# Stage-1 start-up for the first batch: input loads, modulation rows and the hidden-state split spread over more engines, buffers and PSUM banks

A Trainium2 kernel in raw Bass, reviewed for correctness before it was run.

## The reference

~~~python
import numpy as np
import jax
import jax.numpy as jnp
def _softmax(x, axis=-1):
    return jax.nn.softmax(x, axis=axis)
def _gelu(x):
    return jax.nn.gelu(x, approximate=True)
def _silu(x):
    return jax.nn.silu(x)
def _sigmoid(x):
    return jax.nn.sigmoid(x)
def _layernorm(x, axis=-1, eps=1e-05):
    m = jnp.mean(x, axis=axis, keepdims=True)
    v = jnp.var(x, axis=axis, keepdims=True)
    return (x - m) / jnp.sqrt(v + eps)
def _scatter_add(tgt, idx, src, axis=0):
    return tgt.at[idx].add(src)
def _segment_sum(src, seg, n):
    return jax.ops.segment_sum(src, seg, n)
kernel_name = 'mk_adaln_d1_jaxref_r4_555c22'
def setup_inputs(seed: int=0):
    np.random.seed(seed)
    _w = jnp.asarray
    def _L0_attn_setup():
        import jax, jax.numpy as jnp
        import numpy as np
        N_HEADS = 16
        D_HEAD = 128
        D_MODEL = 512
        MAXLEN = 512
        key = jax.random.key(seed)
        ks = jax.random.split(key, 9)
        b, t = (2, 512)
        hd = N_HEADS * D_HEAD
        init = 0.02
        return {'x': jax.random.normal(ks[0], (b, t, D_MODEL), dtype=jnp.float32), 'Wq': jax.random.normal(ks[1], (D_MODEL, hd), dtype=jnp.float32) * init, 'bq': jnp.zeros((hd,), dtype=jnp.float32), 'Wk': jax.random.normal(ks[2], (D_MODEL, hd), dtype=jnp.float32) * init, 'bk': jnp.zeros((hd,), dtype=jnp.float32), 'Wv': jax.random.normal(ks[3], (D_MODEL, hd), dtype=jnp.float32) * init, 'bv': jnp.zeros((hd,), dtype=jnp.float32), 'Wo': jax.random.normal(ks[4], (hd, D_MODEL), dtype=jnp.float32) * init, 'bo': jnp.zeros((D_MODEL,), dtype=jnp.float32)}
    _L0_attn_in = _L0_attn_setup()
    def _L0_ffn_setup():
        import jax, jax.numpy as jnp
        import numpy as np
        B, S, H = (2, 256, 512)
        E, K, F = (8, 2, 352)
        N_SHARED = 2
        FS = F * N_SHARED
        ROUTED_SCALE = 1.0
        def _swiglu_mlp(x, wg, wu, wd):
            return jax.nn.silu(x @ wg.T) * (x @ wu.T) @ wd.T
        key = jax.random.key(seed)
        ks = jax.random.split(key, 8)
        def w(k, shape, fan_in):
            return jax.random.normal(k, shape, jnp.float32) * (1.0 / np.sqrt(fan_in))
        return {'hidden_states': jax.random.normal(ks[0], (B, S, H), jnp.float32), 'gate_weight': w(ks[1], (E, H), H), 'w_gate': w(ks[2], (E, F, H), H), 'w_up': w(ks[3], (E, F, H), H), 'w_down': w(ks[4], (E, H, F), F), 'sw_gate': w(ks[5], (FS, H), H), 'sw_up': w(ks[6], (FS, H), H), 'sw_down': w(ks[7], (H, FS), FS)}
    _L0_ffn_in = _L0_ffn_setup()
    _L0_c = _w((lambda *s: np.random.randn(*s).astype(np.float32) * 0.05)(4, 512))
    _L0_wmod = _w((lambda *s: np.random.randn(*s).astype(np.float32) * 0.05)(512, 6 * 512) * 512 ** (-0.5))
    _d = {'L0_attn_x': _L0_attn_in['x'], 'L0_attn_Wq': _L0_attn_in['Wq'], 'L0_attn_bq': _L0_attn_in['bq'], 'L0_attn_Wk': _L0_attn_in['Wk'], 'L0_attn_bk': _L0_attn_in['bk'], 'L0_attn_Wv': _L0_attn_in['Wv'], 'L0_attn_bv': _L0_attn_in['bv'], 'L0_attn_Wo': _L0_attn_in['Wo'], 'L0_attn_bo': _L0_attn_in['bo'], 'L0_ffn_gate_weight': _L0_ffn_in['gate_weight'], 'L0_ffn_w_gate': _L0_ffn_in['w_gate'], 'L0_ffn_w_up': _L0_ffn_in['w_up'], 'L0_ffn_w_down': _L0_ffn_in['w_down'], 'L0_ffn_sw_gate': _L0_ffn_in['sw_gate'], 'L0_ffn_sw_up': _L0_ffn_in['sw_up'], 'L0_ffn_sw_down': _L0_ffn_in['sw_down'], 'L0_c': _L0_c, 'L0_wmod': _L0_wmod}
    _x0 = _d['L0_attn_x']
    _d['L0_attn_x'] = jax.random.normal(jax.random.fold_in(jax.random.key(seed), 1), (4, 512, 512), dtype=_x0.dtype)
    del _x0
    return _d
def reference(L0_attn_x, L0_attn_Wq, L0_attn_bq, L0_attn_Wk, L0_attn_bk, L0_attn_Wv, L0_attn_bv, L0_attn_Wo, L0_attn_bo, L0_ffn_gate_weight, L0_ffn_w_gate, L0_ffn_w_up, L0_ffn_w_down, L0_ffn_sw_gate, L0_ffn_sw_up, L0_ffn_sw_down, L0_c, L0_wmod):
    def _L0_attn_ref(x, Wq, bq, Wk, bk, Wv, bv, Wo, bo):
        import jax, jax.numpy as jnp
        import numpy as np
        N_HEADS = 16
        D_HEAD = 128
        D_MODEL = 512
        MAXLEN = 512
        b, t, _ = x.shape
        h, dh = (N_HEADS, D_HEAD)
        scale = 1.0 / np.sqrt(dh).astype(np.float32)
        q = (x @ Wq + bq).reshape(b, h, t, dh)
        k = (x @ Wk + bk).reshape(b, t, h, dh).transpose(0, 2, 3, 1)
        v = (x @ Wv + bv).reshape(b, t, h, dh).transpose(0, 2, 1, 3)
        logits = jnp.einsum('bhtd,bhds->bhts', q, k) * scale
        mask = jnp.triu(jnp.full((t, t), -jnp.inf, dtype=x.dtype), k=1)
        weights = jax.nn.softmax(logits + mask, axis=-1)
        out = jnp.einsum('bhts,bhsd->bhtd', weights, v)
        out = out.transpose(0, 2, 1, 3).reshape(b, t, h * dh)
        return out @ Wo + bo
    def _L0_ffn_ref(hidden_states, gate_weight, w_gate, w_up, w_down, sw_gate, sw_up, sw_down):
        import jax, jax.numpy as jnp
        import numpy as np
        B, S, H = (2, 256, 512)
        E, K, F = (8, 2, 352)
        N_SHARED = 2
        FS = F * N_SHARED
        ROUTED_SCALE = 1.0
        def _swiglu_mlp(x, wg, wu, wd):
            return jax.nn.silu(x @ wg.T) * (x @ wu.T) @ wd.T
        b, s, h = hidden_states.shape
        x = hidden_states.reshape(-1, h)
        T = x.shape[0]
        logits = x.astype(jnp.float32) @ gate_weight.astype(jnp.float32).T
        scores = jax.nn.softmax(logits, axis=-1)
        topk_w, topk_idx = jax.lax.top_k(scores, K)
        topk_w = topk_w / (jnp.sum(topk_w, axis=-1, keepdims=True) + 1e-20)
        topk_w = topk_w * ROUTED_SCALE
        cw = jnp.zeros((T, E), jnp.float32).at[jnp.arange(T)[:, None], topk_idx].add(topk_w)
        g = jax.nn.silu(jnp.einsum('th,efh->tef', x, w_gate)) * jnp.einsum('th,efh->tef', x, w_up)
        expert_out = jnp.einsum('tef,ehf->teh', g, w_down)
        y = jnp.einsum('te,teh->th', cw, expert_out).reshape(b, s, h)
        y = y + _swiglu_mlp(x, sw_gate, sw_up, sw_down).reshape(b, s, h)
        return y
    x = L0_attn_x
    mod = (_silu(L0_c) @ L0_wmod).reshape(L0_c.shape[0], 6, 1, -1)
    sa, ca, ga, sb, cb, gb = (mod[:, 0], mod[:, 1], mod[:, 2], mod[:, 3], mod[:, 4], mod[:, 5])
    ga = (2 * (ga >= 0) - 1) * jnp.maximum(jnp.abs(ga), 0.25)
    gb = (2 * (gb >= 0) - 1) * jnp.maximum(jnp.abs(gb), 0.25)
    h = _layernorm(x, axis=-1) * (1 + ca) + sa
    x = x + ga * _L0_attn_ref(h, L0_attn_Wq, L0_attn_bq, L0_attn_Wk, L0_attn_bk, L0_attn_Wv, L0_attn_bv, L0_attn_Wo, L0_attn_bo)
    h = _layernorm(x, axis=-1) * (1 + cb) + sb
    x = x + gb * _L0_ffn_ref(h, L0_ffn_gate_weight, L0_ffn_w_gate, L0_ffn_w_up, L0_ffn_w_down, L0_ffn_sw_gate, L0_ffn_sw_up, L0_ffn_sw_down)
    return x
_drawn_inputs = setup_inputs
def setup_inputs(seed=0):
    import zlib
    import numpy as np
    out = dict(_drawn_inputs(seed))
    spreads = {'L0_attn_bq': (0.0, 0.8),
     'L0_attn_bk': (0.0, 0.8),
     'L0_attn_bv': (0.0, 0.309),
     'L0_attn_bo': (0.0, 0.29)}
    factors = {'L0_attn_Wq': 8.0, 'L0_attn_Wk': 8.0, 'L0_attn_Wv': 4.167}
    for name, (base, spread) in spreads.items():
        noise = np.random.default_rng([zlib.crc32(name.encode()), seed]).standard_normal(out[name].shape)
        drawn = base * np.exp(spread * noise) if base else spread * noise
        out[name] = jnp.asarray(drawn.astype(out[name].dtype))
    for name, factor in factors.items():
        out[name] = (out[name] * factor).astype(out[name].dtype)
    return out
~~~

## The kernel before

This version passed the check below.

Parts that the change does not touch are left out, as marked.

~~~python
from contextlib import ExitStack
import numpy as np
import concourse.bass as bass
from concourse import mybir
F32 = mybir.dt.float32
F32R = mybir.dt.float32r
I32 = mybir.dt.int32
U32 = mybir.dt.uint32
ALU = mybir.AluOpType
ACT = mybir.ActivationFunctionType
AX_X = mybir.AxisListType.X
P = 128
D = 512
DC = D // P
B = 4
T = 512
TT = T // P
NT = B * TT
N = B * T
H = 16
HP = H // 2
HD = H * P
NIT = HP * B
TRI = TT * (TT + 1) // 2 * P
E = 8
F = 352
FC = 3
FK = [P, P, F - 2 * P]
NX = E + 2
WG, WU, WD = 0, DC * F, 2 * DC * F
WE = 2 * DC * F + FC * D
NCH = 4 * NIT
CH = NX * WE // NCH
NSLOT = 2 * NT + E - 1
# ... lines 35 to 38 left out
NJ = Z0 + NB2
NOH = 40
WGA = F + E
WUA = DC * WGA
WDA = WUA + DC * F
W0 = WE + DC * E
W1 = 2 * W0
MOD_PIECES = {1: 2, 3: 3, 5: 4, 9: 5}
MOD_STORES = {3: 2, 5: 3, 7: 4, 11: 5}
SCALE = float(1.0 / np.sqrt(np.float32(P)))
MASKED = -(2.0 ** 100)
EPS = 1e-5
assert CH * NCH == NX * WE and NSLOT % 2 == 1 and R0 % 2 == 0 and NB1 % 2 == 0 and F == sum(FK)
GATHER = [t for k in range(NB1) for t in (NB1 + k, k)] + list(range(2 * NB1, NT))
TOKENS_AT = [NT + 2, NT + 3]
OUT_BANKS = [0, 1, 6, 7]
ROUTES = [slice(0, NT - TT), slice(NT - TT, NT)]
ROW_AT = [r * (r + 1) // 2 * P for r in range(TT)]
PT_GROUPS = [[(0, 0)], [(1, 0), (3, (TT - 1) * P)], [(2, 0)]]
PT_AT = [0, T, 2 * T]
S_PARTS = [(0, 1), (2,), (3,)]
PT_LEN = [T, T, 2 * P]
COEFS = [("iota", NT * E), ("keep", E * NT), ("edges", E * NT), ("one_e", E), ("tiles", NSLOT * E),
         ("parity", E), ("even", E), ("odd", E), ("next", E), ("load_0", E), ("load_1", E),
         ("lane", P), ("slot_tile", NOH), ("token", NT)]
COEF_AT = {name: sum(w for _, w in COEFS[:i]) for i, (name, _) in enumerate(COEFS)}
COEF_W = sum(w for _, w in COEFS)
def coefficients():
    e, t, j = np.arange(E), np.arange(NT), np.arange(NSLOT)
    rows = {
        "iota": np.tile(e - E, NT),
        "keep": np.tile(t > 0, E),
        "edges": np.tile(P * t, E),
# ... lines 72 to 87 left out
def adaln_layer(nc, x, wq, bq, wk, bk, wv, bv, wo, bo, gate_t, wexp, c_t, wmod, ident_in, causal_in,
                tri_in, coef_in, out):
    ctx = ExitStack()
    with ctx:
        def sem(name):
            return ctx.enter_context(nc.semaphore(name))
        def sbuf(scope, name, shape, dt=F32):
            return scope.enter_context(nc.sbuf_tensor(name, shape, dt))
        def dram(name, shape, dt=F32):
            return nc.dram_tensor(name, shape, dt, kind="Internal").ap()
# ... lines 98 to 103 left out
        bank = [ctx.enter_context(nc.psum_tensor(f"bank{i}", [P, T], F32)) for i in range(8)]
# ... lines 105 to 108 left out
        bv_c = sbuf(ctx, "bv_c", [P, H])
        modc = sbuf(ctx, "modc", [P, 2, DC, B])
        bo_b = sbuf(ctx, "bo_b", [P, D])
        acc = sbuf(ctx, "acc", [P, NT, D])
# ... lines 113 to 120 left out
        acc_cols = acc[:, :, :].rearrange("p t d -> p (t d)")
        stage = [acc_cols[:, s * DC * D:(s + 1) * DC * D].rearrange("p (c n) -> p c n", c=DC) for s in range(3)]
        x_in = acc_cols[:, 3 * DC * D:4 * DC * D].rearrange("p (i n) -> p i n", i=TT)
        s12 = ExitStack()
        h_hi = sbuf(s12, "h_hi", [P, B * DC, T], F32R)
        h_lo = sbuf(s12, "h_lo", [P, B * DC, T], F32R)
        wk_raw = sbuf(s12, "wk_raw", [P, DC, 2 * P])
        wv_raw = sbuf(s12, "wv_raw", [P, DC, 2 * P])
        wo_raw = sbuf(s12, "wo_raw", [P, 2, D])
        wk_hi = sbuf(s12, "wk_hi", [P, DC, 2 * P], F32R)
        wk_lo = sbuf(s12, "wk_lo", [P, DC, 2 * P], F32R)
        s1 = ExitStack()
        wq_hi = sbuf(s1, "wq_hi", [P, DC, HD], F32R)
        wq_lo = sbuf(s1, "wq_lo", [P, DC, HD], F32R)
        q_out = sbuf(s1, "q_out", [P, 4, T])
        h_full = sbuf(s1, "h_full", [P, 2, DC, P])
        c_in = sbuf(s1, "c_in", [P, DC, B])
        c_silu = sbuf(s1, "c_silu", [P, DC, B])
        mod_row = sbuf(s1, "mod_row", [B, 2, D])
        mod_a = sbuf(s1, "mod_a", [B, D])
        mod_s = sbuf(s1, "mod_s", [B, D])
        s1.close()
        s2 = ExitStack()
        wv_hi = sbuf(s2, "wv_hi", [P, DC, 2 * P], F32R)
        wv_lo = sbuf(s2, "wv_lo", [P, DC, 2 * P], F32R)
        k_hi = sbuf(s2, "k_hi", [P, 2, T], F32R)
        k_lo = sbuf(s2, "k_lo", [P, 2, T], F32R)
        q_hi = sbuf(s2, "q_hi", [P, 2, T], F32R)
        q_lo = sbuf(s2, "q_lo", [P, 2, T], F32R)
        q_raw = sbuf(s2, "q_raw", [P, H, 64])
        wo_hi = sbuf(s2, "wo_hi", [P, 2, D], F32R)
        wo_lo = sbuf(s2, "wo_lo", [P, 2, D], F32R)
        v_hi = sbuf(s2, "v_hi", [P, TT, 2 * P], F32R)
        v_lo = sbuf(s2, "v_lo", [P, TT, 2 * P], F32R)
        o_hi = sbuf(s2, "o_hi", [P, 2, T], F32R)
# ... lines 156 to 211 left out
        j_t = sbuf(s3, "j_t", [P, NSLOT, E])
        j_f = sbuf(s3, "j_f", [P, 6, NSLOT])
        tab = sbuf(s3, "tab", [P, 6, NSLOT], I32)
        s3.close()
        g_hi, g_lo = (w[:, 0:WUA].rearrange("p (c n) -> p c n", c=DC)[:, :, F:WGA] for w in (w_hi, w_lo))
        def cf(name, width, *dims):
            a = coef[:, COEF_AT[name]:COEF_AT[name] + width]
            return a.rearrange(*dims[0:1], **dims[1]) if dims else a
        const_ld = sem("const_ld")
        c_ld = sem("c_ld")
        stage_ld = [sem(f"stage_ld{s}") for s in range(3)]
        x_ld = sem("x_ld")
        silu_c = sem("silu_c")
        mod_full = sem("mod_full")
        mod_ev = sem("mod_ev")
        mod_st = [sem("mod_st0"), sem("mod_st1")]
        modt_full = sem("modt_full")
        modc_ok = sem("modc_ok")
        wq_hi_ok = sem("wq_hi_ok")
        wq_ok = sem("wq_ok")
        dchain = sem("dve_chain")
        mh_ok = sem("minus_half_ok")
        split_hi = sem("split_hi")
        ln_chain = sem("ln_chain")
        ln_var = sem("ln_var")
        ln_seed = sem("ln_seed")
        xn_ok = sem("xn_ok")
        tx_full = sem("tx_full")
        hf_ok = sem("h_full_ok")
        hhi_ok = sem("h_hi_ok")
        hlo_ok = sem("h_lo_ok")
        q_full = sem("q_full")
        q_ev = sem("q_ev")
# ... lines 245 to 335 left out
        def wait_apart(eng, *waits):
            waits = [(s, v if isinstance(v, int) else eng.to_reg(v)) for s, v in waits]
            eng.wait_ge(c_ld, 16)
            for s, v in waits:
                eng.wait_ge(s, v)
        def walk_steps(eng, step):
            step(0, 0, True, False)
            with eng.Fori(0, HP - 1) as p:
                for b in range(1, B):
                    step(p, b, False, False)
                step(p + 1, 0, False, False)
            for b in range(1, B):
                step(HP - 1, b, False, b == B - 1)
        x_t = x.rearrange("(t p) d -> p t d", p=P)
        wq_v = wq.rearrange("(c p) n -> p c n", p=P)
        wk_v = wk.rearrange("(c p) n -> p c n", p=P)
        wv_v = wv.rearrange("(c p) n -> p c n", p=P)
# ... lines 353 to 357 left out
        q_v = q_d.rearrange("b j p t -> p b j t")
        loads = [("mod", 0), ("mod", 1)] + [("wq", g) for g in range(4)] + [("mod", m) for m in range(2, 6)]
        load_at = {what: i for i, what in enumerate(loads)}
        def stage1_over(eng):
            eng.wait_ge(q_full, B * H)
            eng.wait_ge(hlo_ok, NT)
            for s in q_st:
                eng.wait_ge(s, 16 * B * H // 4)
            for s in mod_st:
                eng.wait_ge(s, 3 * 16)
        @block.sync
        def _(sp):
            sp.dma_start(c_in[:, :, :], c_t.rearrange("(c p) b -> p c b", p=P)).then_inc(c_ld, 16)
            sp.dma_start(x_in, x_t[:, 0:TT, :]).then_inc(x_ld, 16)
            for i, (kind, m) in enumerate(loads[:-1]):
                if i == 2:
                    sp.dma_start(ident[:, :], ident_in).then_inc(const_ld, 16)
                    sp.dma_start(causal[:, :], causal_in).then_inc(const_ld, 16)
                    sp.dma_start(bq_c[:, :], bq).then_inc(const_ld, 16)
                    sp.dma_start(bk_c[:, :], bk).then_inc(const_ld, 16)
                    sp.dma_start(bv_c[:, :], bv).then_inc(const_ld, 16)
                if i >= 3:
                    was, k = loads[i - 3]
                    if was == "mod":
                        sp.wait_ge(mod_full, k + 1)
                    else:
                        sp.wait_ge(wq_ok, k + 1)
                src = (wmod_v if kind == "mod" else wq_v)[:, :, m * D:(m + 1) * D]
                sp.dma_start(stage[i % 3], src).then_inc(stage_ld[i % 3], 16)
                if i == 5:
                    for r in range(2):
                        sp.wait_ge(mod_ev, r + 1)
                        sp.dma_start(mod_d[:, r * D:(r + 1) * D], mod_row[:, r, :]).then_inc(mod_st[r], 16)
            sp.dma_start(bo_b[:, :], bo.to_broadcast([P, D])).then_inc(bo_ld, 16)
            sp.dma_start(wk_raw[:, :, :], wk_v[:, :, 0:2 * P]).then_inc(wk_ld, 16)
            sp.dma_start(wv_raw[:, :, :], wv_v[:, :, 0:2 * P]).then_inc(wv_ld, 16)
            sp.dma_start(wo_raw[:, :, :], wo_v[:, 0:2, :]).then_inc(wo_ld, 16)
            def q_rows(b, more):
                if more:
                    sp.wait_ge(tx_full, b * TT + TT)
                    sp.dma_start(x_in, x_t[:, bass.ds((b + 1) * TT, TT), :]).then_inc(x_ld, 16)
                for j in range(H):
                    sp.wait_ge(q_ev, b * H + (j + 1))
                    sp.dma_start(q_v[:, bass.ds(b, 1), j, :], q_out[:, j % 4, :].unsqueeze(1))\
                      .then_inc(q_st[j % 4], 16)
                    if not more and j == 3:
                        sp.wait_ge(mod_full, 3)
                        i = len(loads) - 1
                        sp.dma_start(stage[i % 3], wmod_v[:, :, 5 * D:6 * D]).then_inc(stage_ld[i % 3], 16)
                    if not more and j in MOD_STORES:
                        store_mod(MOD_STORES[j])
            def store_mod(m):
                sp.wait_ge(mod_ev, m + 1)
                sp.dma_start(mod_d[:, m * D:(m + 1) * D], mod_row[:, m % 2, :]).then_inc(mod_st[m % 2], 16)
            with sp.Fori(0, B - 1) as b:
                q_rows(b, True)
            q_rows(B - 1, False)
            stage1_over(sp)
            def load_q(p, b):
# ... lines 417 to 424 left out
            def load_xr(b):
                if b:
                    sp.wait_ge(x1_ok, b)
                sp.dma_start(xr[:, :, :], x_t[:, b * TT:(b + 1) * TT, :]).then_inc(xr_ld, 16)
            def store_h2(b):
                sp.wait_ge(h2_ok, b * TT + TT)
                sp.dma_start(rows_t[:, b * TT:(b + 1) * TT, :], h2[:, :, :]).then_inc(h2_st, 16)
            def load_shared(k, at, end):
                src = slice(E * WE + at, E * WE + end)
                for w, wx_d in ((w_hi, wx_hi_d), (w_lo, wx_lo_d)):
# ... lines 435 to 437 left out
                    else:
                        to = slice(at + DC * E, end + DC * E)
                        sp.dma_start(w[:, to].bitcast(F32), wx_d[:, src]).then_inc(we_ld[k], 16)
            def step(p, b, first, last):
                n = p * B + b
# ... lines 443 to 478 left out
            for s in range(2):
                sp.wait_ge(mod_st[s], 3 * 16)
            walk_steps(sp, step)
            load_mods(3)
# ... lines 483 to 496 left out
            def routed(r, k):
# ... lines 498 to 501 left out
                for s in range(2):
                    with sp.If(load[s]):
                        sp.dma_start(w_hi[:, s * W1:s * W1 + WE].bitcast(F32), wx_hi_d[:, bass.ds(nxt * WE, WE)])\
                          .then_inc(w_ld[s], 16)
                        sp.dma_start(w_lo[:, s * W1:s * W1 + WE].bitcast(F32), wx_lo_d[:, bass.ds(nxt * WE, WE)])\
                          .then_inc(w_ld[s], 16)
                if not (isinstance(r, int) and r == 0):
                    store_y(r - 1, (k + 1) % 2)
            def store_y(r, s):
# ... lines 511 to 519 left out
            for i, t in enumerate(GATHER):
                sp.wait_ge(f_ok, i + 1)
                sp.dma_start(out_t[:, t, :], acc[:, t, :]).then_inc(out_st, 16)
            sp.wait_ge(out_st, 16 * NT)
        @block.gpsimd
        def _(pool):
            pool.memset(mh[:, :], -0.5).then_inc(mh_ok, 1)
            pool.wait_ge(mh_ok, 1)
            def seed(b):
                pool.wait_ge(ln_var, b + 1)
                pool.tensor_tensor(rs0[:, :], ve[:, :], mh[:, :], ALU.pow).then_inc(ln_seed, 1)
            seed(0)
            with pool.Fori(0, B - 1) as b:
                seed(b + 1)
            q_nat_hi = q_hi[:, :, :].rearrange("p h (r j) -> p h r j", j=H)
            q_nat_lo = q_lo[:, :, :].rearrange("p h (r j) -> p h r j", j=H)
            q_in = q_raw[:, :, :].rearrange("p j (h r) -> p h r j", h=2)
            def run(what, base):
                for k, (raw, hi, lo, waits, done) in enumerate(what):
                    wait_apart(pool, *waits)
                    pool.tensor_copy(hi, raw).then_inc(split_hi, 1)
                    pool.wait_ge(split_hi, base + (k + 1))
                    pool.tensor_tensor(lo, raw, hi.bitcast(F32), ALU.subtract).then_inc(done, 1)
            SPB = [7, 6, 7, 7]
            SPP = sum(SPB)
            def base_of(p, b):
                done = 3 + sum(SPB[:b])
                if isinstance(p, int) and p == HP - 1 and b == B - 1:
                    done -= 1
                return p * SPP + done
# ... lines 550 to 660 left out
            def weights_ready(r):
                loads = [pool.value_load(tab[0:1, 1 + s, bass.ds(r, 1)], min_val=32, max_val=32 * E)
                         for s in range(2)]
                own = [] if isinstance(r, int) and r == 0 else [(w_ready, r)]
                wait_apart(pool, (w_ld[0], loads[0]), (w_ld[1], loads[1]), *own)
                pool.memset(sign[:, :], 1.0).then_inc(w_ready, 1)
# ... lines 667 to 674 left out
            for i, t in enumerate(GATHER):
                if i >= TT:
                    pool.wait_ge(f_ok, i - TT + 1)
                for c, rows in enumerate((xr, h2)):
                    pool.indirect_dma_start(
                        out=rows[:, i % TT, :], out_offset=None, in_=y_d,
                        in_offset=bass.IndirectOffsetOnAxis(ap=pos_i[:, c, t:t + 1], axis=0),
                        bounds_check=NSLOT * P - 1, oob_is_err=True).then_inc(g_ld[i], 16)
        @block.scalar
        def _(act):
            act.wait_ge(c_ld, 16)
            act.activation(c_silu[:, :, :], c_in[:, :, :], ACT.Silu).then_inc(silu_c, 1)
            for g in range(4):
                i = load_at["wq", g]
                act.wait_ge(stage_ld[i % 3], 16 * (i // 3 + 1))
                act.activation(wq_hi[:, :, g * D:(g + 1) * D], stage[i % 3], ACT.Copy).then_inc(wq_hi_ok, 1)
                if g == 0:
                    for i in range(TT):
                        act.wait_ge(hf_ok, i + 1)
                        act.activation(h_hi[:, 0:DC, i * P:(i + 1) * P], h_full[:, i % 2], ACT.Copy)\
                           .then_inc(hhi_ok, 1)
            act.wait_ge(const_ld, 5 * 16)
            def q_rows(b, more, first):
                for j in range(H):
                    act.wait_ge(q_full, b * H + (j + 1))
                    if not (first and j < 4):
                        act.wait_ge(q_st[j % 4], b * (16 * H // 4) + 16 * (j // 4))
                    act.activation(q_out[:, j % 4, :], bank[j % 4][:, :], ACT.Identity,
                                   bias=bq_c[:, j:j + 1]).then_inc(q_ev, 1)
                    if more and j >= 11 and j < 15:
                        i = j - 11
                        wait_apart(act, (hf_ok, b * TT + (TT + i + 1)))
                        act.activation(h_hi[:, bass.ds((b + 1) * DC, DC), i * P:(i + 1) * P], h_full[:, i % 2],
                                       ACT.Copy).then_inc(hhi_ok, 1)
            q_rows(0, True, True)
            with act.Fori(1, B - 1) as b:
                q_rows(b, True, False)
            q_rows(B - 1, False, False)
            stage1_over(act)
            def k_part(p, n, h):
                wait_apart(act, (k_full, n * 2 + (h + 1)))
                act.activation(k_hi[:, h, :], bank[h][:, :], ACT.Identity,
                               bias=bk_c[:, bass.ds(p * 2 + h, 1)]).then_inc(k_hi_ok, 1)
            k_part(0, 0, 0)
            k_part(0, 0, 1)
            def bias_rows(b):
                act.activation(acc[:, b * TT:(b + 1) * TT, :], bo_b[:, :].unsqueeze(1).to_broadcast([P, TT, D]),
                               ACT.Copy).then_inc(acc_ok, 1)
            def step(p, b, first, last):
                n = p * B + b
                def exps(i):
# ... lines 726 to 729 left out
                    for r in rows:
                        at = ROW_AT[r] - ROW_AT[rows[0]]
                        ins = act.activation(prob[:, h, ROW_AT[r]:ROW_AT[r] + (r + 1) * P],
                                             bank[2 + i % 2][:, at:at + (r + 1) * P], ACT.Exp,
                                             bias=neg_max[:, h, r:r + 1], scale=SCALE,
                                             accum_out=row_sum[:, h, r:r + 1])
                    ins.then_inc(s_exp, 1)
# ... lines 737 to 743 left out
                def v_part(g):
# ... lines 745 to 747 left out
                    act.activation(v_hi[:, 2 * g:2 * g + 2, :], bank[g][:, :].rearrange("p (i n) -> p i n", i=2),
                                   ACT.Copy).then_inc(v_hi_ok, 1)
                def pt_part(h, g):
                    if g == 0 and not (first and h == 0):
                        act.wait_ge(o_full, n * 2 + h)
                    act.wait_ge(pt_full, n * 6 + (3 * h + g + 1))
                    act.activation(pt_hi[:, PT_AT[g]:PT_AT[g] + PT_LEN[g]], bank[4 + g % 2][:, 0:PT_LEN[g]],
                                   ACT.Copy).then_inc(pt_hi_ok, 1)
                def o_part(h):
                    free = [(wo_full, n * TT)] if h == 0 and not first else []
                    wait_apart(act, *free, (o_full, n * 2 + (h + 1)))
                    act.activation(o_hi[:, h, :], bank[6 + h][:, :], ACT.Identity,
                                   bias=bv_c[:, bass.ds(p * 2 + h, 1)]).then_inc(o_hi_ok, 1)
                pn = p if b < B - 1 else p + 1
                if first:
# ... lines 763 to 801 left out
            def xt_part(n, s):
                act.wait_ge(xt_full, n + 1)
                act.activation(xt_hi[:, s], bank[2][:, :].rearrange("p (c n) -> p c n", c=DC), ACT.Copy)\
                   .then_inc(xt_hi_ok, 1)
            def job(n, s, prev, nxt, tile=None, batch=None, route=False):
                act.wait_ge(gt_full, n + 1)
                if route:
                    act.activation(lg[:, bass.ds(n, 1), :], bank[0][:, F:WGA].unsqueeze(1), ACT.Copy).then_inc(lg_ok, 1)
                act.activation(gate_s[:, s, :], bank[0][:, 0:F], ACT.Silu).then_inc(silu_ok, 1)
                if prev:
# ... lines 812 to 816 left out
                if batch is not None:
                    wait_apart(act, (h2_st, batch * 16 + 16))
                if tile is not None:
                    load_xin(n + 3, 1 - s, tile)
# ... lines 821 to 827 left out
            def y_part(m, s):
                act.wait_ge(y_full, m + 1)
                if not (isinstance(m, int) and m < R0 + 2):
                    act.wait_ge(y_st[s], (m - (R0 + s)) * 8)
                act.activation(y_sb[:, s, :], bank[4 + s][:, :], ACT.Copy).then_inc(y_ev, 1)
            def weigh_first(i):
                act.wait_ge(g_ld[i], 32)
                act.activation(xr[:, i % TT, :], xr[:, i % TT, :], ACT.Copy,
                               scale=top_w[:, 0, GATHER[i]:GATHER[i] + 1]).then_inc(f_w1, 1)
            xt_part(0, 0)
            load_xin(2, 0, 2)
# ... lines 839 to 848 left out
            with act.Fori(1, B - 1) as b:
                quad0(b, False)
            job(NT - 4, 0, "shared", True, NT - 1, None, True)
            scores(0)
# ... lines 853 to 873 left out
        def _(pe):
            def mm3(dst, terms):
                k, last = 0, 3 * len(terms) - 1
                for sh, sl, mh_, ml in terms:
                    for a, m in ((sh, mh_), (sh, ml), (sl, mh_)):
                        ins = pe.matmul(dst, a, m, start=(k == 0), stop=(k == last))
                        k += 1
                return ins
            pe.wait_ge(silu_c, 1)
            def mod_piece(m):
                i = load_at["mod", m]
                pe.wait_ge(stage_ld[i % 3], 16 * (i // 3 + 1))
                if m >= 1:
                    pe.wait_ge(mod_ev, m)
                for c in range(DC):
                    ins = pe.matmul(bank[6][0:B, :], c_silu[:, c, :], stage[i % 3][:, c, :],
                                    start=(c == 0), stop=(c == DC - 1))
                ins.then_inc(mod_full, 1)
            def transposes(b, i):
                pe.wait_ge(xn_ok, b * TT + (i + 1))
                if not (isinstance(b, int) and b == 0 and i < 2):
                    pe.wait_ge(hf_ok, b * TT + (i - 1))
                for c in range(DC):
                    ins = pe.transpose(bank[4 + i % 2][:, c * P:(c + 1) * P], x_in[:, i, c * P:(c + 1) * P],
                                       ident[:, :])
                ins.then_inc(tx_full, 1)
            mod_piece(0)
            pe.wait_ge(const_ld, 5 * 16)
            transposes(0, 0)
            transposes(0, 1)
            mod_piece(1)
            for m in range(2):
                pe.wait_ge(mod_ev, m + 1)
                for c in range(DC):
                    ins = pe.transpose(bank[7][:, (m * DC + c) * B:(m * DC + c + 1) * B],
                                       mod_row[:, m, c * P:(c + 1) * P], ident[0:B, 0:B])
            ins.then_inc(modt_full, 1)
            for i in range(2, TT):
                transposes(0, i)
            def q_rows(b, more, first):
                def hidden(h, c):
                    return h[:, bass.ds(b * DC + c, 1), :].rearrange("p a t -> p (a t)")
                pe.wait_ge(hlo_ok, b * TT + TT)
                for j in range(H):
                    if first and j % 4 == 0:
                        pe.wait_ge(wq_ok, j // 4 + 1)
                    if not (first and j < 4):
                        pe.wait_ge(q_ev, b * H + (j - 3))
                    mm3(bank[j % 4][:, :],
                        [(wq_hi[:, c, j * P:(j + 1) * P], wq_lo[:, c, j * P:(j + 1) * P],
                          hidden(h_hi, c), hidden(h_lo, c)) for c in range(DC)]).then_inc(q_full, 1)
                    if more and j >= 10 and j < 14:
                        transposes(b + 1, j - 10)
                    if not more and j in MOD_PIECES:
                        mod_piece(MOD_PIECES[j])
            q_rows(0, True, True)
            with pe.Fori(1, B - 1) as b:
                q_rows(b, True, False)
            q_rows(B - 1, False, False)
            pe.wait_ge(q_ev, B * H)
            pe.wait_ge(mod_ev, 6)
            pe.wait_ge(hlo_ok, NT)
            def keys(n, pair, b, h, chunks):
                if chunks[0] == 0:
                    pe.wait_ge(wk_ok, pair + 1)
                    if not (isinstance(n, int) and n == 0):
                        pe.wait_ge(v_ok, n * 2 + (h - 1))
                for c in chunks:
                    for k, (a, m) in enumerate(((wk_hi, h_hi), (wk_hi, h_lo), (wk_lo, h_hi))):
                        ins = pe.matmul(bank[h][:, :], a[:, c, h * P:(h + 1) * P], m[:, b * DC + c, :],
                                        start=(c == 0 and k == 0), stop=(c == DC - 1 and k == 2))
# ... lines 945 to 948 left out
            def out_tile(m, pair, i, after):
# ... lines 950 to 952 left out
                if after:
                    pe.wait_ge(*after)
                mm3(bank[(OUT_BANKS if isinstance(m, int) and m == NIT - 1 else OUT_BANKS[0:2] * 2)[i]][:, :],
                    [(o_hi[:, h, i * P:(i + 1) * P], o_lo[:, h, i * P:(i + 1) * P],
                      wo_hi[:, h, :], wo_lo[:, h, :]) for h in range(2)]).then_inc(wo_full, 1)
# ... lines 958 to 1082 left out
            def down(m, s, wofs, free, at=WD):
# ... lines 1084 to 1086 left out
                mm3(bank[4 + s][:, :],
                    [(ht_hi[0:FK[f], f, :], ht_lo[0:FK[f], f, :], w_hi[0:FK[f], wcol(wofs, at + f * D, D)],
                      w_lo[0:FK[f], wcol(wofs, at + f * D, D)]) for f in range(FC)]).then_inc(y_full, 1)
            def job(n, s, wofs, prev_ofs, route=False, prev=True, nxt=True, free=None, up_ld=None, prev_at=WD,
                    gathered=False):
                half(n, s, wofs, 0, route)
# ... lines 1093 to 1151 left out
            def routed(j):
                for k in range(2):
# ... lines 1154 to 1157 left out
                    at = offset(r)
                    if isinstance(j, int) and j == 0:
                        prev_ofs, free = W1 if k == 0 else was, (y_gb, n - 2)
                    else:
                        prev_ofs = was if k == 1 else offset(r - 1)
                        free = (y_gb, R0) if isinstance(j, int) and j == 1 and k == 0 else (y_ev, r - 2)
                    pe.wait_ge(w_ready, r + 1)
                    job(n, k, at, prev_ofs, free=free, gathered=True)
# ... lines 1166 to 1176 left out
                job(n, n % 2, 0, 0, nxt=n + 1 < NJ, free=(y_ev, NSLOT + k - 2) if k < 3 else (y_gb, R0 + k - 2))
            turn_mid(NJ - 1, (NJ - 1) % 2)
            down(NJ - 1, (NJ - 1) % 2, 0, (y_gb, R0 + NB2 - 2))
        @block.vector
        def _(dve):
            dc = [0]
            def link(ins):
                dc[0] += 1
                ins.then_inc(dchain, 1)
                dve.wait_ge(dchain, dc[0])
            def mod_piece(m):
                dst = mod_row[:, m % 2, :]
                if m >= 2:
                    dve.wait_ge(mod_st[m % 2], 16 * (m // 2))
                dve.wait_ge(mod_full, m + 1)
                src = bank[6][0:B, :]
                if m in (1, 4):
                    dve.tensor_scalar(dst, src, 1.0, None, ALU.add).then_inc(mod_ev, 1)
                elif m in (0, 3):
                    dve.tensor_copy(dst, src).then_inc(mod_ev, 1)
                else:
                    link(dve.tensor_scalar(mod_a[:, :], src, -1.0, None, ALU.mult))
                    link(dve.tensor_tensor(mod_a[:, :], mod_a[:, :], src, ALU.max))
                    link(dve.tensor_scalar(mod_a[:, :], mod_a[:, :], 0.25, None, ALU.max))
                    link(dve.tensor_scalar(mod_s[:, :], src, 0.0, 2.0, ALU.is_ge, ALU.mult))
                    dve.scalar_tensor_tensor(out=dst, in0=mod_s[:, :], scalar=-1.0, in1=mod_a[:, :],
                                             op0=ALU.add, op1=ALU.mult).then_inc(mod_ev, 1)
            def norm_stats(b, base):
                wait_apart(dve, (x_ld, b * 16 + 16))
                k = [0]
                def chain(ins):
                    k[0] += 1
                    ins.then_inc(ln_chain, 1)
                    wait_apart(dve, (ln_chain, base + k[0]))
                for i in range(TT):
                    ins = dve.bn_stats(stat[:, i, :], x_in[:, i, :])
                chain(ins)
                for i in range(TT):
                    ins = dve.bn_aggr(mv[:, i, :], stat[:, i, :])
                chain(ins)
                dve.tensor_scalar(ve[:, :], mv[:, :, 1], EPS, None, ALU.add).then_inc(ln_var, 1)
                dve.wait_ge(ln_seed, b + 1)
                chain(dve.tensor_tensor(nt1[:, :], rs0[:, :], rs0[:, :], ALU.mult))
                chain(dve.tensor_tensor(nt2[:, :], nt1[:, :], ve[:, :], ALU.mult))
                chain(dve.tensor_scalar(nt1[:, :], nt2[:, :], -0.5, 1.5, ALU.mult, ALU.add))
                chain(dve.tensor_tensor(rstd[:, :], nt1[:, :], rs0[:, :], ALU.mult))
                for i in range(TT):
                    dve.tensor_scalar(x_in[:, i, :], x_in[:, i, :], mv[:, i, 0:1], rstd[:, i:i + 1],
                                      ALU.subtract, ALU.mult).then_inc(xn_ok, 1)
            LN_CHAIN = 6
            def modulate(b, i, first):
                dve.wait_ge(tx_full, b * TT + (i + 1))
                if not (first and i < 2):
                    dve.wait_ge(hlo_ok, b * TT + (i - 1))
                for c in range(DC):
                    ins = dve.tensor_scalar(h_full[:, i % 2, c, :], bank[4 + i % 2][:, c * P:(c + 1) * P],
                                            modc[:, 1, c, bass.ds(b, 1)], modc[:, 0, c, bass.ds(b, 1)],
                                            ALU.mult, ALU.add)
                ins.then_inc(hf_ok, 1)
            def h_low(b, i):
                dve.wait_ge(hhi_ok, b * TT + (i + 1))
                to = (slice(None), bass.ds(b * DC, DC), slice(i * P, (i + 1) * P))
                dve.tensor_tensor(h_lo[to], h_full[:, i % 2], h_hi[to].bitcast(F32), ALU.subtract)\
                    .then_inc(hlo_ok, 1)
            def wq_low(g):
                i = load_at["wq", g]
                dve.wait_ge(wq_hi_ok, g + 1)
                dve.tensor_tensor(wq_lo[:, :, g * D:(g + 1) * D], stage[i % 3],
                                  wq_hi[:, :, g * D:(g + 1) * D].bitcast(F32), ALU.subtract).then_inc(wq_ok, 1)
            norm_stats(0, 0)
            mod_piece(0)
            dve.wait_ge(const_ld, 5 * 16)
            mod_piece(1)
            wq_low(0)
            dve.wait_ge(modt_full, 1)
            dve.tensor_copy(modc[:, :, :, :].rearrange("p m c b -> p (m c b)"), bank[7][:, 0:2 * DC * B])\
                .then_inc(modc_ok, 1)
            dve.wait_ge(modc_ok, 1)
            for i in range(TT):
                modulate(0, i, True)
                if i:
                    h_low(0, i - 1)
            h_low(0, TT - 1)
            for g in range(1, 4):
                wq_low(g)
            def batch(b, first=False):
                norm_stats(b, b * LN_CHAIN)
                for i in range(TT):
                    modulate(b, i, False)
                    if i:
                        h_low(b, i - 1)
                h_low(b, TT - 1)
            with dve.Fori(1, B) as b:
                batch(b)
            for m in range(2, 6):
                mod_piece(m)
            stage1_over(dve)
            def low(dst, src, hi, bias, done):
                if bias is None:
                    dve.tensor_tensor(dst, src, hi.bitcast(F32), ALU.subtract).then_inc(done, 1)
                else:
                    dve.scalar_tensor_tensor(out=dst, in0=src, scalar=bias, in1=hi.bitcast(F32),
                                             op0=ALU.add, op1=ALU.subtract).then_inc(done, 1)
            def k_part(p, n, h):
                dve.wait_ge(k_hi_ok, n * 2 + (h + 1))
# ... lines 1282 to 1284 left out
            dve.wait_ge(wv_hi_ok, 1)
            dve.tensor_tensor(wv_lo[:, :, :], wv_raw[:, :, :], wv_hi[:, :, :].bitcast(F32), ALU.subtract)\
               .then_inc(wv_ok, 1)
            k_part(0, 0, 0)
            k_part(0, 0, 1)
            def step(p, b, first, last):
# ... lines 1291 to 1311 left out
                def invert(i):
                    h, rows = i // 3, S_PARTS[i % 3]
                    dve.wait_ge(s_exp, n * 6 + (i + 1))
                    cols = slice(rows[0], rows[-1] + 1)
                    dve.reciprocal(row_inv[:, h, cols], row_sum[:, h, cols]).then_inc(inv_ok, 1)
                def v_part(g):
                    dve.wait_ge(v_hi_ok, n * 2 + (g + 1))
# ... lines 1319 to 1415 left out
            def c_rows(b, t):
                dve.scalar_tensor_tensor(out=h2[:, t, :], in0=acc[:, b * TT + t, :], scalar=mv[:, t, 0:1],
                                         in1=mods[:, b, 2, :], op0=ALU.subtract, op1=ALU.mult).then_inc(c_xn, 1)
                dve.wait_ge(c_xn, b * TT + (t + 1))
                dve.scalar_tensor_tensor(out=h2[:, t, :], in0=h2[:, t, :], scalar=rstd[:, t:t + 1],
                                         in1=mods[:, b, 1, :], op0=ALU.mult, op1=ALU.add).then_inc(h2_ok, 1)
            C_CHAIN = 5
# ... lines 1423 to 1495 left out
            def less_max(tiles):
                dve.wait_ge(lg_ok, tiles.stop)
                link(dve.tensor_reduce(r1[:, 0, tiles], lg[:, tiles, :], AX_X, ALU.max))
                dve.tensor_tensor(ra[:, tiles, :], lg[:, tiles, :], bt(r1[:, 0, tiles], tiles),
                                  ALU.subtract).then_inc(rt_sub, 1)
            def softmax(k):
                tiles = ROUTES[k]
# ... lines 1503 to 1674 left out
def kernel(**inputs):
# ... lines 1676 to 1695 left out
    args = {k: nc.dram_tensor(k, v.shape, mybir.dt.from_np(v.dtype), kind="ExternalInput").ap()
            for k, v in arrays.items()}
    out = nc.dram_tensor("out", (N, D), F32, kind="ExternalOutput").ap()
# ... lines 1699 to 1702 left out
~~~

## The change

The change shortens the path to the first Q projection. The first batch of `x` arrives as four tile loads with their own semaphores, ScalarE evacuates the first two modulation rows, and GpSimd makes the high half of the first `Wq` block. Batch 0 gets four separate transpose banks and four hidden buffers (two in `h_full`, two borrowed from `q_out`), so ScalarE and VectorE can modulate tiles side by side without waiting on a two-deep ring. The `1 +` of the scale row moves into the copy that fills `modc`.

~~~diff
--- before.py
+++ after.py
@@ -139,8 +139,9 @@
         mod_row = sbuf(s1, "mod_row", [B, 2, D])
         mod_a = sbuf(s1, "mod_a", [B, D])
         mod_s = sbuf(s1, "mod_s", [B, D])
         s1.close()
+        h0 = [h_full[:, 0], h_full[:, 1]] + [q_out[:, k, :].rearrange("p (c n) -> p c n", c=DC) for k in (2, 3)]
         s2 = ExitStack()
         wv_hi = sbuf(s2, "wv_hi", [P, DC, 2 * P], F32R)
         wv_lo = sbuf(s2, "wv_lo", [P, DC, 2 * P], F32R)
         k_hi = sbuf(s2, "k_hi", [P, 2, T], F32R)
@@ -220,8 +221,11 @@
         const_ld = sem("const_ld")
         c_ld = sem("c_ld")
         stage_ld = [sem(f"stage_ld{s}") for s in range(3)]
         x_ld = sem("x_ld")
+        x0_ld = [sem(f"x0_ld{i}") for i in range(TT)]
+        wq0_hi_ok = sem("wq0_hi_ok")
+        h0_ok = sem("h0_full_ok")
         silu_c = sem("silu_c")
         mod_full = sem("mod_full")
         mod_ev = sem("mod_ev")
         mod_st = [sem("mod_st0"), sem("mod_st1")]
@@ -367,10 +371,12 @@
                 eng.wait_ge(s, 3 * 16)
         @block.sync
         def _(sp):
             sp.dma_start(c_in[:, :, :], c_t.rearrange("(c p) b -> p c b", p=P)).then_inc(c_ld, 16)
-            sp.dma_start(x_in, x_t[:, 0:TT, :]).then_inc(x_ld, 16)
             for i, (kind, m) in enumerate(loads[:-1]):
+                if i == 1:
+                    for t in range(TT):
+                        sp.dma_start(x_in[:, t, :], x_t[:, t, :]).then_inc(x0_ld[t], 16)
                 if i == 2:
                     sp.dma_start(ident[:, :], ident_in).then_inc(const_ld, 16)
                     sp.dma_start(causal[:, :], causal_in).then_inc(const_ld, 16)
                     sp.dma_start(bq_c[:, :], bq).then_inc(const_ld, 16)
@@ -528,8 +534,11 @@
             def seed(b):
                 pool.wait_ge(ln_var, b + 1)
                 pool.tensor_tensor(rs0[:, :], ve[:, :], mh[:, :], ALU.pow).then_inc(ln_seed, 1)
             seed(0)
+            i = load_at["wq", 0]
+            pool.wait_ge(stage_ld[i % 3], 16 * (i // 3 + 1))
+            pool.tensor_copy(wq_hi[:, :, 0:D], stage[i % 3]).then_inc(wq0_hi_ok, 1)
             with pool.Fori(0, B - 1) as b:
                 seed(b + 1)
             q_nat_hi = q_hi[:, :, :].rearrange("p h (r j) -> p h r j", j=H)
             q_nat_lo = q_lo[:, :, :].rearrange("p h (r j) -> p h r j", j=H)
@@ -683,17 +692,35 @@
         @block.scalar
         def _(act):
             act.wait_ge(c_ld, 16)
             act.activation(c_silu[:, :, :], c_in[:, :, :], ACT.Silu).then_inc(silu_c, 1)
-            for g in range(4):
+            for m in range(2):
+                act.wait_ge(mod_full, m + 1)
+                act.activation(mod_row[:, m, :], bank[6][0:B, :], ACT.Copy).then_inc(mod_ev, 1)
+            def hidden0(i):
+                act.wait_ge(modc_ok, 2)
+                act.wait_ge(tx_full, i + 1)
+                for c in range(DC):
+                    ins = act.activation(h0[i][:, c, :], bank[2 + i][:, c * P:(c + 1) * P], ACT.Identity,
+                                         bias=modc[:, 0, c, 0:1], scale=modc[:, 1, c, 0:1])
+                ins.then_inc(hf_ok, 2 if i == TT - 1 else 1)
+            def high0(i):
+                if i == 0:
+                    act.wait_ge(h0_ok, 1)
+                else:
+                    act.wait_ge(hf_ok, TT if i == TT - 1 else i)
+                act.activation(h_hi[:, 0:DC, i * P:(i + 1) * P], h0[i], ACT.Copy).then_inc(hhi_ok, 1)
+            hidden0(1)
+            high0(0)
+            hidden0(2)
+            high0(1)
+            hidden0(3)
+            high0(2)
+            high0(3)
+            for g in range(1, 4):
                 i = load_at["wq", g]
                 act.wait_ge(stage_ld[i % 3], 16 * (i // 3 + 1))
                 act.activation(wq_hi[:, :, g * D:(g + 1) * D], stage[i % 3], ACT.Copy).then_inc(wq_hi_ok, 1)
-                if g == 0:
-                    for i in range(TT):
-                        act.wait_ge(hf_ok, i + 1)
-                        act.activation(h_hi[:, 0:DC, i * P:(i + 1) * P], h_full[:, i % 2], ACT.Copy)\
-                           .then_inc(hhi_ok, 1)
             act.wait_ge(const_ld, 5 * 16)
             def q_rows(b, more, first):
                 for j in range(H):
                     act.wait_ge(q_full, b * H + (j + 1))
@@ -890,26 +917,26 @@
                                     start=(c == 0), stop=(c == DC - 1))
                 ins.then_inc(mod_full, 1)
             def transposes(b, i):
                 pe.wait_ge(xn_ok, b * TT + (i + 1))
-                if not (isinstance(b, int) and b == 0 and i < 2):
+                if not (isinstance(b, int) and b == 0):
                     pe.wait_ge(hf_ok, b * TT + (i - 1))
                 for c in range(DC):
-                    ins = pe.transpose(bank[4 + i % 2][:, c * P:(c + 1) * P], x_in[:, i, c * P:(c + 1) * P],
+                    dst = bank[2 + i if isinstance(b, int) and b == 0 else 4 + i % 2]
+                    ins = pe.transpose(dst[:, c * P:(c + 1) * P], x_in[:, i, c * P:(c + 1) * P],
                                        ident[:, :])
                 ins.then_inc(tx_full, 1)
             mod_piece(0)
+            mod_piece(1)
             pe.wait_ge(const_ld, 5 * 16)
             transposes(0, 0)
-            transposes(0, 1)
-            mod_piece(1)
             for m in range(2):
                 pe.wait_ge(mod_ev, m + 1)
                 for c in range(DC):
                     ins = pe.transpose(bank[7][:, (m * DC + c) * B:(m * DC + c + 1) * B],
                                        mod_row[:, m, c * P:(c + 1) * P], ident[0:B, 0:B])
             ins.then_inc(modt_full, 1)
-            for i in range(2, TT):
+            for i in range(1, TT):
                 transposes(0, i)
             def q_rows(b, more, first):
                 def hidden(h, c):
                     return h[:, bass.ds(b * DC + c, 1), :].rearrange("p a t -> p (a t)")
@@ -1185,15 +1212,14 @@
                 ins.then_inc(dchain, 1)
                 dve.wait_ge(dchain, dc[0])
             def mod_piece(m):
                 dst = mod_row[:, m % 2, :]
-                if m >= 2:
-                    dve.wait_ge(mod_st[m % 2], 16 * (m // 2))
+                dve.wait_ge(mod_st[m % 2], 16 * (m // 2))
                 dve.wait_ge(mod_full, m + 1)
                 src = bank[6][0:B, :]
-                if m in (1, 4):
+                if m == 4:
                     dve.tensor_scalar(dst, src, 1.0, None, ALU.add).then_inc(mod_ev, 1)
-                elif m in (0, 3):
+                elif m == 3:
                     dve.tensor_copy(dst, src).then_inc(mod_ev, 1)
                 else:
                     link(dve.tensor_scalar(mod_a[:, :], src, -1.0, None, ALU.mult))
                     link(dve.tensor_tensor(mod_a[:, :], mod_a[:, :], src, ALU.max))
@@ -1201,15 +1227,18 @@
                     link(dve.tensor_scalar(mod_s[:, :], src, 0.0, 2.0, ALU.is_ge, ALU.mult))
                     dve.scalar_tensor_tensor(out=dst, in0=mod_s[:, :], scalar=-1.0, in1=mod_a[:, :],
                                              op0=ALU.add, op1=ALU.mult).then_inc(mod_ev, 1)
             def norm_stats(b, base):
-                wait_apart(dve, (x_ld, b * 16 + 16))
                 k = [0]
                 def chain(ins):
                     k[0] += 1
                     ins.then_inc(ln_chain, 1)
                     wait_apart(dve, (ln_chain, base + k[0]))
+                if not isinstance(b, int):
+                    wait_apart(dve, (x_ld, b * 16))
                 for i in range(TT):
+                    if isinstance(b, int):
+                        dve.wait_ge(x0_ld[i], 16)
                     ins = dve.bn_stats(stat[:, i, :], x_in[:, i, :])
                 chain(ins)
                 for i in range(TT):
                     ins = dve.bn_aggr(mv[:, i, :], stat[:, i, :])
@@ -1223,12 +1252,11 @@
                 for i in range(TT):
                     dve.tensor_scalar(x_in[:, i, :], x_in[:, i, :], mv[:, i, 0:1], rstd[:, i:i + 1],
                                       ALU.subtract, ALU.mult).then_inc(xn_ok, 1)
             LN_CHAIN = 6
-            def modulate(b, i, first):
+            def modulate(b, i):
                 dve.wait_ge(tx_full, b * TT + (i + 1))
-                if not (first and i < 2):
-                    dve.wait_ge(hlo_ok, b * TT + (i - 1))
+                dve.wait_ge(hlo_ok, b * TT + (i - 1))
                 for c in range(DC):
                     ins = dve.tensor_scalar(h_full[:, i % 2, c, :], bank[4 + i % 2][:, c * P:(c + 1) * P],
                                             modc[:, 1, c, bass.ds(b, 1)], modc[:, 0, c, bass.ds(b, 1)],
                                             ALU.mult, ALU.add)
@@ -1239,31 +1267,37 @@
                 dve.tensor_tensor(h_lo[to], h_full[:, i % 2], h_hi[to].bitcast(F32), ALU.subtract)\
                     .then_inc(hlo_ok, 1)
             def wq_low(g):
                 i = load_at["wq", g]
-                dve.wait_ge(wq_hi_ok, g + 1)
+                dve.wait_ge(wq_hi_ok, g)
                 dve.tensor_tensor(wq_lo[:, :, g * D:(g + 1) * D], stage[i % 3],
                                   wq_hi[:, :, g * D:(g + 1) * D].bitcast(F32), ALU.subtract).then_inc(wq_ok, 1)
             norm_stats(0, 0)
-            mod_piece(0)
-            dve.wait_ge(const_ld, 5 * 16)
-            mod_piece(1)
-            wq_low(0)
             dve.wait_ge(modt_full, 1)
-            dve.tensor_copy(modc[:, :, :, :].rearrange("p m c b -> p (m c b)"), bank[7][:, 0:2 * DC * B])\
-                .then_inc(modc_ok, 1)
-            dve.wait_ge(modc_ok, 1)
+            cols = modc[:, :, :, :].rearrange("p m c b -> p m (c b)")
+            for m in range(2):
+                dve.tensor_scalar(cols[:, m, :], bank[7][:, m * DC * B:(m + 1) * DC * B], float(m), None,
+                                  ALU.add).then_inc(modc_ok, 1)
+            dve.wait_ge(modc_ok, 2)
+            dve.wait_ge(tx_full, 1)
+            for c in range(DC):
+                ins = dve.tensor_scalar(h0[0][:, c, :], bank[2][:, c * P:(c + 1) * P],
+                                        modc[:, 1, c, 0:1], modc[:, 0, c, 0:1], ALU.mult, ALU.add)
+            ins.then_inc(h0_ok, 1)
+            i = load_at["wq", 0]
+            dve.wait_ge(wq0_hi_ok, 1)
+            dve.tensor_tensor(wq_lo[:, :, 0:D], stage[i % 3], wq_hi[:, :, 0:D].bitcast(F32),
+                              ALU.subtract).then_inc(wq_ok, 1)
             for i in range(TT):
-                modulate(0, i, True)
-                if i:
-                    h_low(0, i - 1)
-            h_low(0, TT - 1)
+                dve.wait_ge(hhi_ok, i + 1)
+                to = (slice(None), slice(0, DC), slice(i * P, (i + 1) * P))
+                dve.tensor_tensor(h_lo[to], h0[i], h_hi[to].bitcast(F32), ALU.subtract).then_inc(hlo_ok, 1)
             for g in range(1, 4):
                 wq_low(g)
-            def batch(b, first=False):
+            def batch(b):
                 norm_stats(b, b * LN_CHAIN)
                 for i in range(TT):
-                    modulate(b, i, False)
+                    modulate(b, i)
                     if i:
                         h_low(b, i - 1)
                 h_low(b, TT - 1)
             with dve.Fori(1, B) as b:
~~~

## The check

The check is the build for the chip, then a run in the instruction-level simulator with its race detector on. The run must end, and the outputs must be finite and agree with the reference within bounds. The ways it can end:

A. it passes
B. a data race: two accesses to the same memory (SBUF, PSUM or DRAM) that nothing orders, a PSUM bank conflict among them
C. a semaphore race: a wait that different increments can meet, or an increment or clear that is not ordered with a wait and can change what the wait sees
D. deadlock or hang: instructions wait on each other for ever, whether the build finds the cycle, the simulator stops, or the run times out
E. NaN or inf turns up in an output or on the way
F. wrong values: finite, but they differ from the reference by more than the check allows
G. a read of memory that was never written or still holds another tile's data, or an access out of bounds
H. the build refuses the kernel: no space, an operand or instruction that the hardware rules do not allow, or a check of the builder such as low-precision accumulation
I. the chip stops the program with an error

## The review, before the run

**Shared `hf_ok`, now raised by two engines.** ScalarE raises it by 1, 1 and 2 (`2 if i == TT - 1 else 1`), so it reads 1, 2, 4.
- `high0(1)`, `high0(2)` and `high0(3)` wait for 1, 2 and 4, each the count of its own tile.
- PE `transposes(1, 0)` waits for 3, which only the step to 4 meets. `transposes(1, 1)` waits for 4.
- VectorE's first increment (to 5) follows `hhi_ok >= 4` and `tx_full >= 5`, so it cannot satisfy any ScalarE or PE wait aimed at batch 0.
- Later batches still start from 4.

**PSUM banks in batch 0.** Tiles 0 to 3 use banks 2 to 5.
- Bank 2 is read by VectorE after `tx_full >= 1`. Banks 3 to 5 are read by ScalarE after `tx_full >= i + 1`.
- Q matmuls reuse banks 2 and 3 only after `pe.wait_ge(hlo_ok, b * TT + TT)`, which follows every evacuation.
- Batch 1 reuses bank 4 after `hf_ok >= 3` and bank 5 after `hf_ok >= 4`.
- Bank 6 alternates between PE and ScalarE through `mod_full` and `mod_ev`. Bank 7 is read after `modt_full`.

**`h0[2]` and `h0[3]` inside `q_out`.** ScalarE overwrites `q_out[:, 2]` at `j == 2` with no `q_st` wait. That write needs `q_full >= 3`, and PE began only after `hlo_ok >= 4`. The low-half reads on VectorE and the high-half reads on ScalarE are therefore finished. The rearrange gives [128, 4, 128], which matches `h_hi[:, 0:DC, ...]`.

**`h_full` reuse by batch 1.** `modulate(1, 0)` waits for `hlo_ok >= 3` and `modulate(1, 1)` for 4. Tiles 0 and 1 are read out by then.

**`stage[2]` and `wq_hi[:, :, 0:D]`.** GpSimd waits for `stage_ld[2] >= 16`. VectorE waits for `wq0_hi_ok` before `wq_lo`, and SP refills the slot after `wq_ok >= 1`. `wq_hi_ok` now counts 1 to 3, and `dve.wait_ge(wq_hi_ok, g)` matches for g = 1 to 3. `wq_ok` still totals 4.

**`x_in`.** Each `bn_stats` of batch 0 waits for its own `x0_ld[i]`. `x_ld` now counts only batches 1 to 3, and `b * 16` asks for 16, 32 and 48. SP reloads after `tx_full >= 4`.

**`mod_row` and `mod_d`.** Row 1 reaches `mod_d` without the `+ 1`. The later visible reader, `c_rows`, multiplies by `mods[:, b, 2, :]` and adds `mods[:, b, 1, :]`. That fits slots starting at piece 2 (ga, sb, 1 + cb), not pieces 0 and 1. `modc` gets its one from `float(m)`. VectorE pieces 2 to 5 wait for `mod_st` at 16, 16, 32, 32, which SP supplies. `mod_ev` passes from ScalarE to VectorE only after PE has waited for 2 and after SP's own two waits.

**Removed `const_ld` wait on VectorE.** PE waits for `const_ld` at 80 before its first transpose, and VectorE then waits for `tx_full`. The order survives transitively.

**Deadlock.** VectorE normalises without needing PE. PE finishes both modulation pieces with ScalarE, transposes tile 0, then makes `modc`'s source. GpSimd's copy waits only for seed 0 and an SP load that has no earlier blocking wait. No cycle appears.

**Numerics.** `Identity` with per-partition scale and bias computes the same affine form; it may differ in the last rounding. The high/low split is the same arithmetic. A router tie flip is very unlikely.

**Least trusted place.** The compute increment of 2 on `hf_ok` deserves the least trust. The Trainium skill's overview states that compute semaphores step by 1, and no other visible compute instruction uses another step. If the builder enforced this it would refuse the kernel, but `then_inc` takes an amount and the counts work. Six more semaphores and the unseen readers of `mod_d` are smaller doubts.

A 84%, B 4%, C 3%, D 1%, E 1%, F 3%, G 1%, H 3%, I 0%

Forecast: A

## The result

The version passed the check. It also gave the right result on a Trainium2 chip.

## Which parts matter

Each of these was run through the same check:

- the change without its part at lines 371 to 687 (from `sp.dma_start(x_in, x_t[:, 0:TT, :]).then_inc(x_ld, 16)`) of the kernel before: deadlocked ("DeadlockException: Deadlock detected! / simulate(): machine quiescent with 28 timeline(s) still parked — deadlock: /   core 0 I-1040: parked on SemWait { wait: SyncWait { sync_type: semaphore, id: 125, ant_name: Some("ln_var"), wait_mode: sem_ge_imm, wait_value: Some(1), wait_reg: None }, receive_overhead_ns: 35 }")
- the change without its part at lines 1227 to 1265 (from `def modulate(b, i, first):`) of the kernel before: failed with a data race ("PsumBankConflict: PSUM bank conflict (core 0): DVE READ(bank6) and the earlier Activation READ(bank6) both use PSUM bank 6, partitions 0-31, and nothing orders them: the earlier instruction is Activation instruction #2 and engine DVE is only synchronized with Activation instructions through #1. Two engines may not access one 2048-byte PSUM bank within the same 32-partition quadrant at the same time, reads included and whether or not their bytes overlap (here partitions 0-3 on Activation and 0-3 on DVE): the bank is one single-ported RAM per partition and")

## Why

The check passed, and the chip gave the right result. The orders below are read from the code, except where a run is named.

**The input load and its waiters.** SP loads each tile of batch 0 with `.then_inc(x0_ld[t], 16)`. VectorE waits `dve.wait_ge(x0_ld[i], 16)` before each `bn_stats`. `x_ld` now counts only batches 1 to 3, and `wait_apart(dve, (x_ld, b * 16))` asks for 16, 32 and 48.

The run without lines 371 to 687 shows the pairing. There SP raises `x_ld` once and never `x0_ld`. In code order VectorE waits on `x0_ld[0]` first and raises `ln_var` only afterwards. GpSimd's `seed(0)` waits for that `ln_var`, and the tool reports a waiter on `ln_var >= 1`. VectorE's own park is inferred. The same range holds GpSimd's copy and ScalarE's start, so the run does not test those separately.

**Bank 6.** ScalarE now evacuates pieces 0 and 1 after `act.wait_ge(mod_full, m + 1)`. VectorE must therefore no longer read them. Its pieces 2 to 5 come later, and the chain that orders them is ScalarE's `mod_ev`, PE's `pe.wait_ge(mod_ev, m)`, the next `mod_full`, then VectorE.

The run that restores lines 1227 to 1265 brings back VectorE's `mod_piece(0)` beside ScalarE's evacuation. Both then wait for the same `mod_full` value, and nothing stands between the two reads. The tool reports a bank 6 conflict between VectorE and Activation. Two reads are enough.

**`hf_ok`.** VectorE makes tile 0 and signals `h0_ok`. ScalarE makes tiles 1 to 3 and raises `hf_ok` to 1, 2 and 4, through `2 if i == TT - 1 else 1`. Batch 0 thus ends at 4, the base that the waits with `b * TT` expect.

With a last step of 1, `high0(3)` would wait for 4 at a count of 3. The next raise is VectorE's `modulate(1, 0)`, which stands after a wait for `hhi_ok` at 4. `high0(3)` itself supplies that fourth `hhi_ok`, so neither engine could move (not run). The pass shows that a compute step of 2 builds and simulates here.

**Borrowed memory.** `h0[2]` and `h0[3]` lie in `q_out` slots 2 and 3. ScalarE's first Q write into slot 2 needs `q_full` at 3. PE starts Q only after `pe.wait_ge(hlo_ok, b * TT + TT)`, so all four hidden tiles have been read by then. The same wait protects banks 2 and 3, which hold transposes first and Q later. Without it a Q matmul could overwrite the unread transpose in bank 3 (not run).

Banks 4 and 5 are reused by batch 1 after `hf_ok` reaches 3 and 4. Since ScalarE's count steps from 2 to 4, both waits are met only once tile 3 is done.

**The scale's one.** ScalarE copies rows 0 and 1 unchanged, and `float(m)` adds 0 or 1 as `modc` is filled. `mod_piece` now adds one only at `m == 4`. Dropping the addition in one place without adding it in the other would give finite wrong values (not run).

**Not settled.** No run isolates the `hf_ok` step, the `q_out` alias, the `wq0_hi_ok` path or the `float(m)` term. Readers of `mod_d` rows 0 and 1 in lines left out are covered only by the pass.

## On a chip

The version was run on a Trainium2 chip and gave the right result. The PSUM page of the Trainium skill says a collision is raised when two engines access one bank and quadrant at the same time, so a clean chip run alone would not prove that every pair is ordered; the simulator's race detector carries that part. Nothing shown says whether the start-up became faster.

## The review in hindsight

The forecast was right. The deciding step was the count of `hf_ok` as 1, 2, 4, checked against each waiter and against VectorE's first raise to 5. Beside it stood the observation that `hlo_ok >= 4` guards both the Q banks and the `q_out` slots.

The treatment of `x_in` was also right: it paired `x0_ld[i]` with each `bn_stats` and recounted `x_ld` as 16, 32 and 48. The deadlocked run shows that this pairing was load-bearing.

The review's line "Bank 6 alternates between PE and ScalarE through `mod_full` and `mod_ev`" is right for batch 0, which its heading names. It does not mention VectorE, which still reads bank 6 for pieces 2 to 5; the review treats the passing of `mod_ev` to VectorE separately, under `mod_row`. The order holds through PE, but the run with VectorE's old start restored failed between ScalarE and VectorE on this very bank. Naming all three engines and the removal of `mod_piece(0)` and `mod_piece(1)` would have made the line complete.

The least trusted place, the step of 2, was fairly raised and fairly kept at a few per cent. The build accepted it.

## What to carry to other kernels

When an evacuation moves to another engine, check that the old engine's read is gone and that its later reads of the same bank are ordered behind the new reader. Two reads of one PSUM bank and quadrant by different engines already conflict when nothing orders them, as the bank 6 run shows. When one load semaphore is split into several, check every waiter against the new producer and recount the old semaphore for the remaining trips; one side without the other can stop the kernel, as the `ln_var` deadlock shows.
